# A change to a kernel

A Trainium2 kernel in raw Bass. Each change is traced through the code before it is run; then its result is given, and at the end why.

## The inputs

The reference program's inputs, by name, type and shape:

~~~text
x: float32 [3125, 128]
src: int32 [53125]
dst: int32 [53125]
edge_attr_32: float32 [53125, 32]
L0_gnn_Wq: float32 [128, 128]
L0_gnn_bq: float32 [128]
L0_gnn_Wk: float32 [128, 128]
L0_gnn_bk: float32 [128]
L0_gnn_Wv: float32 [128, 128]
L0_gnn_bv: float32 [128]
L0_gnn_We: float32 [32, 8]
L0_gnn_be: float32 [8]
L0_gnn_Wo: float32 [128, 128]
L0_gnn_bo: float32 [128]
L1_gnn_W: float32 [128, 128]
L1_gnn_b: float32 [128]
~~~

## The kernel

This version passes the check below. Parts that the changes do not touch are left out, as marked.

~~~python
from contextlib import ExitStack
import numpy as np
import concourse.bass as bass
from concourse import mybir
F32 = mybir.dt.float32
BF16 = mybir.dt.bfloat16
F16 = mybir.dt.float16
I32 = mybir.dt.int32
ALU = mybir.AluOpType
ACT = mybir.ActivationFunctionType
AX_X = mybir.AxisListType.X
P = 128
N = 3125
NT = 25
NPAD = NT * P
# ... lines 16 to 18 left out
GROUPS = -(-E // GE)
H = 8
DH = 16
D = 128
EF = 32
C = H * (DH + 1)
HT = H * T
BIG = -1.0e30
EPS_LN = 1e-5
ATANH_MAX = 1.0 - 1e-5
# ... lines 29 to 34 stand in the diff
HALF = 7
TB = CH[2][0]
LASTCUT = 3
TV = T - 2
class Steps:
    def __init__(self, nc, eng, sem, base):
        self.nc, self.eng, self.sem, self.base, self.k = nc, eng, sem, base, 0
    def mark(self, ins):
        self.k += 1
        ins.then_inc(self.sem, 1)
    def sync(self):
        self.eng.wait_ge(self.sem, self.base + self.k)
    def then(self, ins):
        self.mark(ins)
        self.eng.wait_ge(self.sem, self.base + self.k)
# ... lines 50 to 61 left out
ROW0 = [min(max(round((t + 0.5) * P * N / E - W / 2), 0), P - W) for t in range(T)]
# ... lines 63 to 74 left out
def rsqrt(link, y, v, t, meanwhile=None):
    nc_v = link.nc.vector
    def then(ins):
        link.mark(ins)
        if meanwhile:
            meanwhile()
        link.sync()
    then(nc_v.tensor_scalar(y.bitcast(I32), v.bitcast(I32), 1, None, ALU.logical_shift_right))
    then(nc_v.tensor_scalar(y.bitcast(I32), y.bitcast(I32), -1.0, float(0x5F3759DF), ALU.mult, ALU.add))
    for _ in range(3):
        then(nc_v.tensor_tensor(t, y, y, ALU.mult))
        then(nc_v.scalar_tensor_tensor(out=t, in0=t, scalar=-0.5, in1=v, op0=ALU.mult, op1=ALU.mult))
        then(nc_v.scalar_tensor_tensor(out=y, in0=t, scalar=1.5, in1=y, op0=ALU.add, op1=ALU.mult))
def build(nc, x, src_t, dst_t, dst_before, dst_after, dst_first, dst_run, src_run, attr, wqkv, bqkv, we, be, wo, bo, w1t, b1,
# ... lines 89 to 91 left out
    x2_tab = nc.dram_tensor("x2_tab", (NPAD, D + 1), F32, kind="Internal").ap()
# ... lines 93 to 99 left out
    with ExitStack() as ctx:
        def sb(name, shape, dt=F32):
            return ctx.enter_context(nc.sbuf_tensor(name, shape, dt))
        def pb(name, shape, dt=F32):
            return ctx.enter_context(nc.psum_tensor(name, shape, dt))
        def sem(name):
            return ctx.enter_context(nc.semaphore(name))
        ident = sb("ident", [P, P])
# ... lines 108 to 111 left out
        zero_rows = sb("zero_rows", [NPAD - N, D + 1])
        wqkv_s = sb("wqkv_s", [P, 3 * D])
# ... lines 114 to 119 left out
        w1_s = sb("w1_s", [P, D])
# ... lines 121 to 145 left out
        od_s = sb("od_s", [HI, LO])
        oh_hi = sb("oh_hi", [P, 2, HI, T], BF16)
        rep_hi = sb("rep_hi", [P, LO, T], BF16)
# ... lines 149 to 156 stand in the diff
        neg_mean = sb("neg_mean", [P, NT])
        rs_a = sb("rs_a", [P, NT])
        rs_t = sb("rs_t", [P, NT])
        qkv = sb("qkv", [P, 2, PCH, 3 * D])
# ... lines 161 to 184 left out
        fb = sb("fb", [P, H])
        rden = sb("rden", [P, H])
        agn = sb("agn", [P, D])
# ... lines 188 to 196 stand in the diff
        dinv_t = sb("dinv_t", [P, NT])
        sm = sb("sm", [P, 8, NT])
        rat = sb("rat", [P, NT])
        lnv = sb("lnv", [P, NT])
# ... lines 201 to 208 left out
        def place(tile, at, n=DG * T):
# ... lines 210 to 226 left out
        counts = xt[:, :, 0:D]
# ... lines 228 to 248 left out
        ps_s = [pb(f"ps_s{i}", [P, 512]) for i in range(2)]
# ... lines 250 to 265 left out
        s_xin = [sem(f"s_xin{i}") for i in range(NT // PCH)]
# ... lines 267 to 286 left out
        s_hT = sem("s_hT")
        s_qkvp = sem("s_qkvp")
# ... lines 289 to 326 left out
        s_agn = sem("s_agn")
        s_agTp = sem("s_agTp")
        s_agT = sem("s_agT")
# ... lines 330 to 339 stand in the diff
        s_b1d = sem("s_b1d")
        s_hs = sem("s_hs")
        s_hsst = sem("s_hsst")
# ... lines 343 to 345 left out
        s_pad = sem("s_pad")
        s_x2l = [sem(f"s_x2l{i}") for i in range(NT // PCH)]
# ... lines 348 to 376 left out
        (s_n_got, s_n_agn, s_n_agTp, s_n_agT, s_n_o, s_n_x2, s_n_put, s_n_own) = (
            s_xwin[0], s_agn, s_agTp, s_agT, s_o, s_x2, s_x2st, s_dB)
# ... lines 379 to 384 left out
        def node_rows(tab):
            return tab.rearrange("(p n) d -> p n d", n=NT)
        qkv_banks = [ps_q[0], ps_q[1], ps_r, ps_c]
        sum_banks = [ps_r, ps_f]
        count_banks = [ps_q[0], ps_q[1], ps_s[0], ps_s[1], ps_b, ps_c]
        turned = [ps_f, ps_c]
        def h1_of(i):
            bank = [ps_q[0], ps_q[1], ps_s[0], ps_s[1], ps_b, ps_r, turned[1]][i // 4]
            return bank[:, i % 4 * D:(i % 4 + 1) * D]
# ... lines 394 to 399 left out
        def _(sp):
            for c in range(NT // PCH):
                rows = slice(PCH * c, PCH * c + PCH)
                sp.dma_start(xt[:, rows, 0:D], node_rows(x)[:, rows, :]).then_inc(s_xin[c], 16)
                if c == 0:
                    sp.dma_start(ident[:], ident_in).then_inc(s_id, 16)
                if c == 2:
                    sp.dma_start(wqkv_s[:], wqkv).then_inc(s_w, 16)
# ... lines 408 to 421 left out
            for c in range(NT // PCH):
                rows = slice(PCH * c, PCH * c + PCH)
                if c == NT // PCH - 1:
                    sp.wait_ge(s_qkv, PCH * c + LASTCUT)
                    sp.dma_start(node_rows(kv_tab)[:, PCH * c:PCH * c + LASTCUT, :], qkv[:, c % 2, 0:LASTCUT, D:3 * D])\
                        .then_inc(s_kvt[c % 2], 16)
                sp.wait_ge(s_qkv, PCH * (c + 1))
                cut = rows.start + (LASTCUT if c == NT // PCH - 1 else 0)
                sp.dma_start(node_rows(kv_tab)[:, cut:rows.stop, :], qkv[:, c % 2, cut - rows.start:, D:3 * D])\
                    .then_inc(s_kvt[c % 2], 16)
                sp.dma_start(node_rows(q_tab)[:, rows, :], qkv[:, c % 2, :, 0:D]).then_inc(s_tab[c % 2], 16)
# ... lines 433 to 437 left out
            def base_of(g):
                return sp.value_load(base_i[0:1, g:g + 1] if known(g) else base_i[0:1, bass.ds(g, 1)],
                                     min_val=0, max_val=N - P)
# ... lines 441 to 456 left out
            def load_nodes(g, b):
                w = base_of(g)
                if not (known(g) and g < 2):
                    wait_apart(sp, s_x2, 2 * g - 2, (s_base, 1))
                sp.dma_start(xwin[:, b, 0:D], x[bass.ds(w, P), :]).then_inc(s_xwin[b], 16)
            def store_nodes(g, b):
                w = base_of(g)
                wait_apart(sp, s_x2, 2 * g + 2, (s_base, 1))
# ... lines 465 to 470 stand in the diff
                load_dloc(1, 1)
                sp.wait_ge(s_partrow, 2)
                sp.dma_start(line_tab, part_rows[:]).then_inc(s_line_st, 16)
# ... lines 474 to 483 left out
                sp.dma_start(x2_tab[N:NPAD, :], zero_rows[:]).then_inc(s_pad, 16)
# ... lines 485 to 494 left out
                turn(GROUPS - 1, 1, more=False)
                store_nodes(GROUPS - 2, 0)
                sp.wait_ge(s_od, GROUPS)
# ... lines 498 to 506 stand in the diff
                sp.wait_ge(s_partrow, 2)
                sp.wait_ge(s_e_blank, 3)
                for i in range(NT):
                    sp.dma_start(state_tab[P * i:P * i + P, :], e_new).then_inc(s_e_init, 16)
                sp.dma_start(od_tab.rearrange("(p n) o -> p (n o)", n=NT), od_t[:]).then_inc(s_e_init, 16)
# ... lines 512 to 517 left out
                with sp.Fori(0, NT) as n:
                    sp.dma_start(e_old, state_tab[bass.ds(n * P, P), :]).then_inc(s_n_got, 16)
                    sp.dma_start(e_kv[:, 0:D], x[bass.ds(n * P, P), :]).then_inc(s_n_got, 16)
                    wait_apart(sp, s_n_x2, 2 * n + 2, (s_base, 1))
# ... lines 522 to 530 stand in the diff
                rows = slice(PCH * c, PCH * c + PCH)
                sp.wait_ge(s_hs, PCH * (c + 1))
                sp.dma_start(node_rows(hs_tab)[:, rows, :], hs_t[:, rows, :]).then_inc(s_hsst, 16)
            sp.wait_ge(s_dvst, 16)
            def load_window(g, b):
# ... lines 536 to 538 left out
                sp.dma_start(xwin[:, b, 0:D], x2_tab[bass.ds(w, P), 0:D]).then_inc(s_xw1[b], 16)
                sp.dma_start(xwin[:, b, D:D + 1], dinv_tab[bass.ds(w, P), :]).then_inc(s_xw1[b], 16)
            def store_out(g, b):
                w = base_of(g)
                wait_apart(sp, s_y1, g + 1, (s_base, 1))
                if not (known(g) and g == 0):
# ... lines 545 to 550 stand in the diff
                    for b in range(2):
                        store_out(2 * n + b - 2, b)
                        load_window(2 * n + b, b)
                store_out(GROUPS - 2, 0)
                store_out(GROUPS - 1, 1)
                sp.wait_ge(s_yst, 16 * GROUPS)
            with sp.Else():
# ... lines 558 to 561 left out
                def node_tile(n, rows=P):
                    sp.dma_start(e_old[:, 0:D], sum_tab[bass.ds(n * P, P), :]).then_inc(s_n_got1, 16)
                    sp.dma_start(xwin[:, 0, 0:D], x2_tab[bass.ds(n * P, P), 0:D]).then_inc(s_n_got1, 16)
                    sp.dma_start(xwin[:, 0, D:D + 1], dinv_tab[bass.ds(n * P, P), :]).then_inc(s_n_got1, 16)
                    wait_apart(sp, s_n_y1, n + 1, (s_base, 1))
                    sp.dma_start(out[bass.ds(n * P, rows), :], y_out[0:rows, 0, :]).then_inc(s_n_put1, 16)
# ... lines 568 to 570 left out
                node_tile(NT - 1, N - (NT - 1) * P)
        @block.gpsimd
        def _(pool):
# ... lines 574 to 580 left out
            def gather(g, b):
                wait_apart(pool, s_idx, g + 1, (s_pool0, 1))
                for c, (t0, t1) in enumerate(CH):
# ... lines 584 to 599 left out
            with pool.Else():
# ... lines 601 to 604 left out
                with pool.Fori(0, TILES) as k:
                    wait_apart(pool, s_e_idx, 2 * k + 2, (s_pool0, 1))
                    for i, (rows, tab, j) in enumerate(((e_query, q_tab, 0), (e_kv, kv_tab, 1), (e_old, state_tab, 0),
                                                        (e_od[:, 0:1], od_tab, 1))):
                        pool.indirect_dma_start(out=rows, out_offset=None, in_=tab, in_offset=at(j)).then_inc(s_e_got[i], 16)
# ... lines 610 to 613 left out
            pool.wait_ge(s_hsst, 16 * (NT // PCH))
# ... lines 615 to 641 left out
        def _(dve):
# ... lines 643 to 649 left out
            pre.mark(V.memset(c2[:], BIG))
            pre.mark(V.memset(R[:], 0.0))
            pre.mark(V.memset(wv[:], 1.0))
# ... lines 653 to 670 stand in the diff
                    pre.mark(V.bn_stats(st6[:, i, :], xt[:, i, 0:D]))
                pre.sync()
                for i in range(PCH * c, PCH * c + PCH):
                    pre.mark(V.bn_aggr(mv[:, i, :], st6[:, i, :]))
                pre.sync()
                V.tensor_scalar(neg_mean[:, PCH * c:PCH * c + PCH], mv[:, PCH * c:PCH * c + PCH, 0], -1.0, None, ALU.mult)\
                    .then_inc(s_mean, 1)
                if c == 2:
                    dve.wait_ge(s_w, 16 * 2)
                    V.tensor_scalar(wqkv_s[:, 0:D], wqkv_s[:, 0:D], DH ** -0.5, None, ALU.mult).then_inc(s_wq, 1)
                    pre.mark(V.tensor_scalar(bqkv_s[:, 0:D], bqkv_s[:, 0:D], DH ** -0.5, None, ALU.mult))
            pre.then(V.tensor_scalar(ve[:], mv[:, :, 1], EPS_LN, None, ALU.add))
            rsqrt(pre, rs_a[:], ve[:], rs_t[:])
            def qkv_tile(i):
                c = i // PCH
                dve.wait_ge(s_qkvp, i + 1)
                if i % PCH == 0 and c >= 2:
                    dve.wait_ge(s_tab[c % 2], 16 * (c // 2))
                    dve.wait_ge(s_kvt[c % 2], 16 * (c // 2))
                V.scalar_tensor_tensor(out=qkv[:, c % 2, i % PCH, :], in0=qkv_banks[i % 4][:, 0:3 * D], scalar=rs_a[:, i:i + 1],
# ... lines 691 to 699 left out
            def structure(i):
# ... lines 701 to 703 left out
                if i == 3:
                    pre.mark(V.tensor_scalar(base_f[:], first_f[:], float(N - P), None, ALU.min))
                    pre.mark(V.memset(delta[:, 0:1], 0.0))
                if i == 4:
                    V.tensor_copy(base_i[:], base_f[:]).then_inc(s_base, 1)
                    pre.mark(V.tensor_tensor(delta[:, 1:], base_f[:, 1:], base_f[:, :-1], ALU.subtract))
                    pre.mark(V.tensor_tensor(run_row[:], dst_run_i, base_f[:, ::2].unsqueeze(2).to_broadcast([P, DG, T]),
                                             ALU.subtract))
# ... lines 712 to 776 left out
            def edge_one_hots(g, b, ready, t0):
                V.tensor_tensor(S[:, b, t0:T, :], col3(dloc, g)[:, t0:T].unsqueeze(2).to_broadcast([P, T - t0, P]),
                                iota[:].unsqueeze(1).to_broadcast([P, T - t0, P]), ALU.is_equal).then_inc(ready, 1)
# ... lines 780 to 874 left out
            def shifted(g, b, st):
                dve.wait_ge(s_cbT, g + 1)
                st.then(V.tensor_tensor(tmp8[:], mask8(bwd_mask, g), p_c2.unsqueeze(2).to_broadcast([P, H, T]), ALU.add))
                st.then(V.tensor_tensor(tmp8[:], bx[:], tmp8[:], ALU.max))
                V.tensor_tensor(z[:], sc[:], tmp8[:], ALU.subtract).then_inc(s_z, 1)
            def factor(g):
                dve.wait_ge(s_fac, g + 1)
                V.scalar_tensor_tensor(out=facd[:], in0=ident[0:H, 0:H], scalar=fac[:], in1=ident[0:H, 0:H],
                                       op0=ALU.mult, op1=ALU.subtract).then_inc(s_facd, 1)
# ... lines 884 to 889 left out
            def carry(g, b, st):
# ... lines 891 to 894 left out
                st.mark(V.tensor_tensor(R[:, b, 0:C].rearrange("p (h e) -> p h e", h=H),
                                        p_rc[:, 0:C].rearrange("p (h e) -> p h e", h=H),
                                        fb[:].unsqueeze(2).to_broadcast([P, H, DH + 1]), ALU.mult))
# ... lines 898 to 900 left out
            def average(g, b, st):
                dve.wait_ge(s_R, g + 1)
                r3 = R[:, b, 0:C].rearrange("p (h e) -> p h e", h=H)
                st.then(V.tensor_scalar(rden[:].unsqueeze(2), r3[:, :, DH:DH + 1], 1e-10, None, ALU.add))
                st.then(V.reciprocal(rden[:], rden[:]))
                V.tensor_tensor(agn[:].rearrange("p (h d) -> p h d", h=H), r3[:, :, 0:DH],
                                rden[:].unsqueeze(2).to_broadcast([P, H, DH]), ALU.mult).then_inc(s_agn, 1)
            def new_rows(g, b):
                dve.wait_ge(s_o, g + 1)
                dve.wait_ge(s_xwin[b], 16 * ((g - b) // 2 + 1) if known(g) else (g + (2 - b)) * 8)
                if not (known(g) and g < 2):
                    dve.wait_ge(s_x2st, 16 * (g - 1))
                V.tensor_tensor(x2[:, b, 0:D], ps_f[:, D:2 * D], xwin[:, b, 0:D], ALU.add).then_inc(s_x2, 1)
# ... lines 914 to 921 stand in the diff
                if edges:
                    scores(g, b, A, more)
                if edges:
                    scan_partitions(g, b, A)
                if nodes:
                    carry(g - 1, 1 - b, B)
                if edges:
                    backward(g, b, A)
                if nodes:
                    add_sums(g - 1, 1 - b, B)
                if edges:
                    if far:
                        set_idx(g + 2, b, s_idx)
                    scan_partitions_back(g, b, A)
                    shifted(g, b, A)
# ... lines 937 to 939 left out
                if edges:
                    weigh(g, b)
                    first_row(g, A)
# ... lines 943 to 947 left out
                if edges:
                    add_counts(g)
                    factor(g)
                    A.check(NA)
# ... lines 952 to 959 left out
            def edge_tile(k):
# ... lines 961 to 972 left out
                V.tensor_copy(sc_rep, e_sc[:].unsqueeze(2).to_broadcast([P, H, P])).then_inc(s_e_sc, 1)
# ... lines 974 to 979 left out
                V.tensor_tensor(e_exp[:, 0, :], e_old[:, 0:H], e_new[:, 0:H], ALU.subtract).then_inc(s_e_z, 1)
                V.tensor_tensor(e_exp[:, 1, :], e_sc[:], e_new[:, 0:H], ALU.subtract).then_inc(s_e_z, 1)
# ... lines 982 to 985 left out
                V.tensor_copy(w3[:, :, DH:DH + 1], e_exp[:, 1, :].unsqueeze(2)).then_inc(s_e_wv, 1)
                V.tensor_tensor(w3[:, :, 0:DH], e_kv[:, D:2 * D].rearrange("p (h d) -> p h d", h=H),
                                e_exp[:, 1, :].unsqueeze(2).to_broadcast([P, H, DH]), ALU.mult).then_inc(s_e_wv, 1)
# ... lines 989 to 997 left out
            def node_tile(n):
# ... lines 999 to 1003 left out
                V.tensor_tensor(agn[:].rearrange("p (h d) -> p h d", h=H), old3[:, :, 0:DH],
                                rden[:].unsqueeze(2).to_broadcast([P, H, DH]), ALU.mult).then_inc(s_n_agn, 1)
                dve.wait_ge(s_n_o, n + 1)
                V.tensor_tensor(x2[:, 0, 0:D], ps_f[:, D:2 * D], e_kv[:, 0:D], ALU.add).then_inc(s_n_x2, 1)
                V.tensor_copy(x2[:, 0, D:D + 1], e_old[:, H + C:SC]).then_inc(s_n_x2, 1)
                st.check(NN)
            def edge_tile1(k):
# ... lines 1011 to 1013 left out
                V.tensor_scalar(same_dst, ps_s[0][:, 0:P], e_ids[:, 0:1], None, ALU.is_equal).then_inc(s_e_same1, 1)
# ... lines 1015 to 1019 left out
            def node_tile1(n):
                st = Steps(nc, dve, s_n_own1, NN1 * n)
                v_, y_, t_, a_ = [sm1[:, i:i + 1] for i in range(4)]
# ... lines 1023 to 1027 left out
                V.tensor_tensor(nrm[:], ss[:], y_, ALU.mult).then_inc(s_n_norm1, 1)
                dve.wait_ge(s_n_th1, n + 1)
                st.then(V.tensor_scalar(a_, y_, 1e15, th[:], ALU.min, ALU.mult))
                V.scalar_tensor_tensor(out=y_out[:, 0, :], in0=agn[:], scalar=a_, in1=xwin[:, 0, 0:D],
# ... lines 1032 to 1044 left out
            with dve.Else():
# ... lines 1046 to 1050 left out
                V.memset(od_t[:], 0.0).then_inc(s_e_blank, 1)
# ... lines 1052 to 1056 left out
            M_ = Steps(nc, dve, s_dM, 0)
            set_idx(1, 0, s_idx1)
            set_idx(3, 1, s_idx1)
            M_.then(V.tensor_scalar(src_hi, src_run_i[:], -(NT // 2), 1.0 / NT, ALU.add, ALU.mult))
            M_.then(V.tensor_scalar(src_hi, src_hi, ROUND, None, ALU.add))
            M_.then(V.tensor_scalar(src_hi, src_hi, ROUND, None, ALU.subtract))
            M_.then(V.scalar_tensor_tensor(out=src_key, in0=src_hi, scalar=-float(NT), in1=src_run_i[:],
                                           op0=ALU.mult, op1=ALU.add))
            M_.then(V.scalar_tensor_tensor(out=src_key, in0=src_key, scalar=float(W), in1=run_row[:],
                                           op0=ALU.mult, op1=ALU.add))
            for k in range(0, NT * W, P):
# ... lines 1068 to 1094 stand in the diff
            M_.mark(V.tensor_scalar(ser, q_, 1.0 / 9, 1.0 / 7, ALU.mult, ALU.add))
            M_.then(V.reciprocal(t_, t_))
            V.scalar_tensor_tensor(out=rat[:], in0=nc_, scalar=2.0, in1=t_, op0=ALU.mult, op1=ALU.mult).then_inc(s_nc, 1)
            for k in (1.0 / 5, 1.0 / 3, 1.0):
                M_.then(V.tensor_tensor(ser, ser, q_, ALU.mult))
                M_.then(V.tensor_scalar(ser, ser, k, None, ALU.add))
            M_.then(V.tensor_tensor(ser, ser, nc_, ALU.mult))
            dve.wait_ge(s_ln, 1)
            M_.then(V.scalar_tensor_tensor(out=t_, in0=lnv[:], scalar=-0.5, in1=ser, op0=ALU.mult, op1=ALU.add))
# ... lines 1104 to 1110 stand in the diff
                V.scalar_tensor_tensor(out=hs_t[:, i, :], in0=h1_of(i), scalar=a_[:, i:i + 1], in1=b1d[:, i, :],
                                       op0=ALU.mult, op1=ALU.add).then_inc(s_hs, 1)
            V.memset(R[:, 1, :], 0.0).then_inc(s_R1, 1)
            dve.wait_ge(s_hs, NT)
            v_, y_, t_, a_ = [sm1[:, i:i + 1] for i in range(4)]
# ... lines 1116 to 1127 left out
            def out_rows(g, b, more=True, run=None):
                tiles = iter(range(T) if run is not None else ())
                def meanwhile():
                    for t in tiles:
# ... lines 1132 to 1141 left out
                st.mark(V.scalar_tensor_tensor(out=hsq[:, 0, :], in0=agn[:], scalar=1.0, in1=agn[:], op0=ALU.mult,
                                               op1=ALU.mult, accum_out=ss[:]))
                meanwhile()
                st.sync()
                st.mark(V.tensor_scalar(v_, ss[:], 1e-30, None, ALU.max))
                meanwhile()
                st.sync()
                rsqrt(st, y_, v_, t_, meanwhile)
                V.tensor_tensor(nrm[:], ss[:], y_, ALU.mult).then_inc(s_norm1, 1)
# ... lines 1151 to 1187 left out
        def _(act):
            A = nc.scalar
            def centred(i):
                if i % PCH == 0:
                    act.wait_ge(s_mean, i // PCH + 1)
                if i >= 4:
                    act.wait_ge(s_xnT, i - 3)
                A.activation(xn[:, i % 4, :], xt[:, i, 0:D], ACT.Relu, bias=neg_mean[:, i:i + 1]).then_inc(s_xn, 1)
            for i in range(2):
                centred(i)
            for i in range(NT):
                if i + 2 < NT:
                    centred(i + 2)
# ... lines 1201 to 1207 stand in the diff
                if i == 17:
                    act.wait_ge(s_in, 16 * 18)
                    for t in range(T):
                        A.copy(be_r[:, t, :], be_s[:]).then_inc(s_ber, 1)
            def one_hots(g, b, chunks):
                if 0 in chunks and not (known(g) and g < 2):
                    act.wait_ge(s_agg, g - 1)
                for c in chunks:
                    t0, t1 = CH[c]
                    for t in range(t0, t1):
                        A.activation(S[:, b, t, :], iota[:], ACT.Abs, bias=nloc[:, g, t:t + 1] if known(g) else
                                     nloc[:, bass.ds(g, 1), t:t + 1].rearrange("p g t -> p (g t)")).then_inc(s_Sab, 1)
                    act.wait_ge(s_Sab, TA * g + t1)
                    A.activation(S[:, b, t0:t1, :], S[:, b, t0:t1, :], ACT.Relu, bias=1.0, scale=-1.0).then_inc(s_Sa, 1)
            def agg_copy(g):
# ... lines 1223 to 1225 left out
                A.copy(agT[:], ps_f[:, 0:D]).then_inc(s_agT, 1)
            def carry_factor(g):
                act.wait_ge(s_dfac, g + 1)
                A.activation(fac[:], dfac[:], ACT.Exp).then_inc(s_fac, 1)
            def weights(g):
# ... lines 1231 to 1233 left out
                A.activation(wv[:, :, 0:C].rearrange("p t (h e) -> p h t e", e=DH + 1)[:, :, :, DH], z[:], ACT.Exp)\
# ... lines 1235 to 1245 left out
            for h in range(H):
                A.copy(fwd_reset8[:, :, h, :], fwd_reset[:]).then_inc(s_reset8, 1)
                A.copy(bwd_reset8[:, :, h, :], bwd_reset[:, :, ::-1]).then_inc(s_reset8, 1)
# ... lines 1249 to 1258 left out
            with act.Else():
                with act.Fori(0, TILES) as k:
                    wait_apart(act, s_e_z, 2 * k + 2, (s_reset, 2))
                    A.activation(e_exp[:], e_exp[:], ACT.Exp).then_inc(s_e_exp, 1)
# ... lines 1263 to 1278 stand in the diff
            def one_hots1(n, j):
                if not (known(n) and n < 2):
                    act.wait_ge(s_agg1, 2 * n - 2)
                g = 2 * n + 1
                for t0, t1 in CH:
                    for t in range(t0, t1):
                        A.activation(S[:, j, t, :], iota[:], ACT.Abs, bias=nloc[:, g, t:t + 1] if known(g) else
                                     nloc[:, bass.ds(g, 1), t:t + 1].rearrange("p g t -> p (g t)")).then_inc(s_Sab, 1)
                    act.wait_ge(s_Sab, TA * GROUPS + T * n + t1)
                    A.activation(S[:, j, t0:t1, :], S[:, j, t0:t1, :], ACT.Relu, bias=1.0, scale=-1.0).then_inc(s_S1, 1)
            def count_copies(n, banks):
                if 0 in banks and not (known(n) and n == 0):
                    act.wait_ge(s_agg1, 2 * n - 1)
                for k in banks:
                    act.wait_ge(s_cnt, CB * n + k + 1)
                    A.copy(counts[:, :, EB * k:EB * (k + 1)],
# ... lines 1295 to 1313 left out
            with act.Else():
                with act.Fori(0, NT) as n:
                    wait_apart(act, s_n_z1, n + 1, (s_reset, 2))
                    A.activation(hsq[:, 0, :], agn[:], ACT.Square, accum_out=ss[:]).then_inc(s_n_ss1, 1)
                    wait_apart(act, s_n_norm1, n + 1, (s_reset, 2))
                    A.activation(th[:], nrm[:], ACT.Tanh).then_inc(s_n_th1, 1)
        @block.tensor
        def _(pe):
            M = nc.tensor
            pe.wait_ge(s_id, 16)
            def turn_tile(i):
                pe.wait_ge(s_xn, i + 1)
                if i >= 2:
                    pe.wait_ge(s_hT, i - 1)
                M.transpose(ps_s[i % 2][:, 0:D], xn[:, i % 4, :], ident[:]).then_inc(s_xnT, 1)
            turn_tile(0)
            for i in range(NT):
                if i + 1 < NT:
                    turn_tile(i + 1)
                pe.wait_ge(s_hT, i + 1)
                if i == 0:
                    pe.wait_ge(s_w, 16 * 2)
# ... lines 1336 to 1342 stand in the diff
                    M.transpose(ps_b[0:1, 0:P], faults[:], ident[:]).then_inc(s_faultsT, 1)
                if i == 12:
                    pe.wait_ge(s_dloc, 1)
                    for c in range(TILES // DQ):
                        M.transpose(ps_f[0:DQ, c * P:(c + 1) * P],
                                    dloc[:].rearrange("p g t -> p (g t)")[:, c * DQ:(c + 1) * DQ], ident[:]).then_inc(s_dlocT, 1)
            pe.wait_ge(s_part, 1)
            pe.wait_ge(s_orderly, 1)
            M.transpose(ps_b[0:2 * GROUPS, 0:P], part_reset[:].rearrange("p k g -> p (k g)"), ident[:]).then_inc(s_partT, 1)
            def bias(g, b, parts):
                if 0 in parts:
                    if not (known(g) and g == 0):
                        pe.wait_ge(s_sc, g)
                    M.matmul(p_bias, ones_row[:], be_r[:].rearrange("p t h -> p (t h)"), start=True, stop=False)
                    pe.wait_ge(s_attr[b], 32 * ((g - b) // 2 + 1) if known(g) else (g + (2 - b)) * 16)
                for k in parts:
                    r, w = (P, 4 * H) if k < 3 else (EF, H)
                    mm = M.matmul(p_bias[:, 4 * H * k:4 * H * k + w], attr_s[0:r, b, k, :], we4[0:r, 0:w],
# ... lines 1361 to 1363 left out
            def query(g, b, chunks):
                if 0 in chunks:
                    pe.wait_ge(s_qwin[b], 16 * ((g - b) // 2 + 1) if known(g) else (g + (2 - b)) * 8)
                for c in chunks:
# ... lines 1368 to 1372 left out
                    for t in range(t0, t1):
                        mm = M.matmul(ps_q[c % 2][:, (t - t0) * D:(t - t0 + 1) * D], ST[:, b, t, :], qwin[:, b, :],
                                      start=True, stop=True)
                    mm.then_inc(s_qt, 1)
            def turned_front(g):
                pe.wait_ge(s_v1, g + 1)
                M.transpose(p_v1, f1[:, :, T - 1], ident[:]).then_inc(s_v1T, 1)
            def window_sums(g, b, edges=True):
# ... lines 1381 to 1396 left out
                M.matmul(p_fb, isf[:], facd[:], start=True, stop=True).then_inc(s_rc, 1)
            def step(g, b, edges=True, nodes=True, more=True):
# ... lines 1399 to 1404 left out
                if edges:
                    wait_apart(pe, s_cf, g + 1, (s_part, 1))
                    M.transpose(p_c1, c1[:, b, 0:P], ident[0:H, 0:H]).then_inc(s_cfT, 1)
# ... lines 1408 to 1415 left out
                    M.transpose(p_v2, bx[:, :, 0], ident[:]).then_inc(s_v2T, 1)
                    wait_apart(pe, s_cb, g + 1, (s_part, 1))
                    M.transpose(p_c2, c2[:, 1:P + 1], ident[0:H, 0:H]).then_inc(s_cbT, 1)
                if edges and more:
                    query(g + 1, 1 - b, (0,))
                if nodes:
                    pe.wait_ge(s_agn, g)
                    M.transpose(ps_f[:, 0:D], agn[:], ident[:]).then_inc(s_agTp, 1)
# ... lines 1424 to 1426 left out
                if nodes:
                    pe.wait_ge(s_agT, g)
                    if not (known(g) and g == 1):
                        pe.wait_ge(s_x2, 2 * g - 2)
                    M.matmul(ps_f[:, D:2 * D], ones_row[:], bo_s[:], start=True, stop=False)
                    M.matmul(ps_f[:, D:2 * D], agT[:], wo_s[:], start=False, stop=True).then_inc(s_o, 1)
                if edges and more:
                    bias(g + 1, 1 - b, (2, 3))
# ... lines 1435 to 1438 left out
            with pe.If_eq(in_order, 1):
                bias(0, 0, (0, 1, 2, 3))
# ... lines 1441 to 1449 left out
            with pe.Else():
                past = (s_part, 1)
                with pe.Fori(0, TILES) as k:
                    wait_apart(pe, s_e_rep, 2 * k + 2, past)
                    M.transpose(ps_s[0][:, 0:P], dst_rep, ident[:])
                    M.transpose(ps_s[0][:, P:2 * P], src_rep, ident[:]).then_inc(s_e_repT, 1)
                    wait_apart(pe, s_e_attr, 16 * k + 16, past)
                    M.matmul(ps_b[:, 0:H], ones_row[:], be_s[:], start=True, stop=False)
                    M.matmul(ps_b[:, 0:H], e_attr, we4[0:EF, 0:H], start=False, stop=True).then_inc(s_e_bias, 1)
                    wait_apart(pe, s_e_sc, k + 1, past)
                    for h in range(H):
                        mm = M.transpose(ps_q[h // 4][:, h % 4 * P:(h % 4 + 1) * P], sc_rep[:, h, :], ident[:])
                    mm.then_inc(s_e_scT, 1)
                    wait_apart(pe, s_e_wv, 2 * k + 2, past)
                    M.matmul(ps_r[:, 0:C + 1], same_dst, e_wv, start=True, stop=True)
                    M.matmul(ps_r[:, C + 1:C + 2], same_src, e_wv[:, C:C + 1], start=True, stop=True).then_inc(s_e_sum, 1)
                with pe.Fori(0, NT) as n:
                    wait_apart(pe, s_n_agn, n + 1, past)
                    M.transpose(ps_f[:, 0:D], agn[:], ident[:]).then_inc(s_n_agTp, 1)
# ... lines 1469 to 1485 stand in the diff
                for t in range(T):
                    if t % 4 == 0:
                        pe.wait_ge(s_ohr, 2 * T * n + 2 * min(t + 4, T))
                    keys = oh_key(t).rearrange("p (h w) -> p h w", w=W)
                    for k, bank in enumerate(count_banks):
                        if FIRST[k] == t:
                            M.matmul(bank[:, 0:NT * EB], zeros_b[:, 0:P], zeros_b[:, 0:NT * EB], start=True, stop=False)
                        e0, e1 = max(ROW0[t], EB * k), min(ROW0[t] + W, EB * (k + 1))
                        if e0 < e1:
                            mm = M.matmul(bank[:, 0:NT * EB].rearrange("p (h e) -> p h e", e=EB)[:, :, e0 - EB * k:e1 - EB * k],
# ... lines 1496 to 1498 left out
            def carried(g, b):
                pe.wait_ge(s_shift1, g + 1)
                pe.wait_ge(s_R1, g + 1)
                M.matmul(sum_banks[b][:, 0:D], shift[:, b, :], R[:, 1 - b, 0:D], start=False, stop=True).then_inc(s_agg1, 1)
            def counted_sums(n):
# ... lines 1504 to 1506 left out
                for i in range(NT):
                    M.matmul(ps_r[:, 0:D], counts[:, i, :], hs_t[:, i, :], start=(i == 0), stop=False)
                carried(2 * n, 0)
            def gathered_sums(n, j):
                pe.wait_ge(s_S1, NCH * (n + 1))
                pe.wait_ge(s_g1[j], 8 * T * (n + 2 - j))
                for t in range(T):
                    M.matmul(sum_banks[1][:, 0:D], S[:, j, t, :], kv[:, j, t, 0:D], start=(t == 0), stop=False)
# ... lines 1515 to 1530 left out
            with pe.Else():
                with pe.Fori(0, TILES) as k:
                    wait_apart(pe, s_e_rep1, 2 * k + 2, past)
                    M.transpose(ps_s[0][:, 0:P], dst_rep, ident[:]).then_inc(s_e_repT1, 1)
                    wait_apart(pe, s_e_same1, k + 1, past)
                    wait_apart(pe, s_e_got1[0], 16 * k + 16, past)
                    M.matmul(ps_r[:, 0:D], same_dst, e_kv[:, 0:D], start=True, stop=True).then_inc(s_e_sum1, 1)
def kernel(**inputs):
# ... lines 1539 to 1541 left out
    def filled(v, rows, value=0):
# ... lines 1543 to 1552 left out
    before = np.concatenate([np.full(1, -1, np.int32), runs[:-1, T - 1]]).reshape(GROUPS, P).T
    after = np.concatenate([runs[1:, 0], np.full(1, -1, np.int32)]).reshape(GROUPS, P).T
    attr = filled(a["edge_attr_32"], GROUPS * GE).reshape(GROUPS, P, T * EF).transpose(0, 2, 1)
    rows, cols = np.indices((P, P)).astype(np.float32)
# ... lines 1557 to 1580 left out
~~~

## The check

Each version is built for the chip and then run in the instruction-level simulator with its race detector on. The run must end, and the outputs must be finite and agree with the reference within bounds. A version can fail by a data race, a semaphore race, a deadlock, NaN or inf, wrong values, a read of memory that it has not written, or a refusal by the build. The simulator fills memory that was never written with NaN and refuses most reads of bytes that still belong to an earlier tile. The race detector takes semaphore waits and drains, with what follows from them, as order. Queue order serves between TensorE's matmuls and transposes, except in the row-tile case below; on another engine it does not order a compute instruction's write after an earlier compute instruction's read, whatever the distance. It also counts as data races, when nothing orders them, two engines on one PSUM bank and 32-partition quadrant, reads included; two matmuls from different row tiles of one tiling mode into one bank and quadrant; and two Pool instructions in which different Q7 cores both read or both write the same 16 partitions, the cores being counted from each operand's start partition. A wait on an engine's compute instruction covers its earlier compute instructions. Most reads of SBUF or PSUM bytes last written under another tensor's name are refused, padding included.

## Change 1, to the kernel above

~~~diff
--- before.py
+++ after.py
@@ -29,6 +29,11 @@
 SERIES_BELOW = 0.125
 HI, LO = 50, 64
 PCH = 5
+XB = 8
+B1_FIRST = 9
+QUADS = [(4 * k, min(4 * k + 4, NT)) for k in range(-(-NT // 4))]
+LAST_AT = (N - P) // NT
+LAST_IN = NT * (LAST_AT + 1) - (N - P)
 CH = [(0, 4), (4, 8), (8, 12), (12, 13)]
 NCH = len(CH)
 TA = CH[2][1]
@@ -149,8 +154,8 @@
         nloc = sb("nloc", [P, GROUPS, T])
         oh_lo = sb("oh_lo", [P, 2, LO, T], BF16)
         xt = sb("xt", [P, NT, D + 1])
-        xn = sb("xn", [P, 4, D])
-        hT = sb("hT", [P, 2, D])
+        xn = sb("xn", [P, XB, D])
+        hT = sb("hT", [P, 2, 4 * D])
         st6 = sb("st6", [P, NT, 6])
         mv = sb("mv", [P, NT, 2])
         ve = sb("ve", [P, NT])
@@ -188,9 +193,9 @@
         agT = sb("agT", [P, D])
         x2 = sb("x2", [P, 2, D + 1])
         od_t = sb("od_t", [P, NT])
-        v2 = sb("v2", [P, 2, NT])
-        y2 = sb("y2", [P, 2, NT])
-        t2 = sb("t2", [P, 2, NT])
+        v3 = sb("v3", [P, 3, NT])
+        y3 = sb("y3", [P, 3, NT])
+        t3 = sb("t3", [P, 3, NT])
         hsq = sb("hsq", [P, 2, D])
         hsr = sb("hsr", [P, D])
         ss_t = sb("ss_t", [P, NT])
@@ -330,10 +335,13 @@
         s_o = sem("s_o")
         s_x2 = sem("s_x2")
         s_x2st = sem("s_x2st")
+        s_mean2 = sem("s_mean2")
+        s_x2last = sem("s_x2last")
         s_xn2 = sem("s_xn2")
         s_xn2T = sem("s_xn2T")
         s_h2T = sem("s_h2T")
         s_h1 = sem("s_h1")
+        s_ss2 = sem("s_ss2")
         s_nc = sem("s_nc")
         s_ln = sem("s_ln")
         s_dinv = sem("s_dinv")
@@ -465,6 +473,12 @@
                 if not (known(g) and g == 0):
                     wait_apart(sp, s_x2st, 16 * g, (s_base, 1))
                 sp.dma_start(x2_tab[bass.ds(w, P), :], x2[:, b, :]).then_inc(s_x2st, 16)
+            def known_rows():
+                for c in range(NT // PCH):
+                    for p0, p1, n0, n1 in ((0, LAST_AT, PCH * c, PCH * c + PCH),
+                                           (LAST_AT, LAST_AT + 1, PCH * c, min(PCH * c + PCH, NT - LAST_IN)),
+                                           (N // NT, P, PCH * c, PCH * c + PCH)):
+                        sp.dma_start(xt[p0:p1, n0:n1, :], node_rows(x2_tab)[p0:p1, n0:n1, :]).then_inc(s_x2l[c], 16)
             in_order = orderly(sp, (s_base, 1))
             with sp.If_eq(in_order, 1):
                 load_dloc(0, 0)
@@ -498,9 +512,16 @@
                 sp.dma_start(od_tab.rearrange("(h l) o -> h (l o)", l=LO), od_s[:]).then_inc(s_od_st, 16)
                 sp.wait_ge(s_od_st, 16)
                 sp.dma_start(od_t[:], od_tab.rearrange("(p n) o -> p (n o)", n=NT)).then_inc(s_odl, 16)
+                sp.wait_ge(s_x2st, 16 * (GROUPS - 1))
+                sp.wait_ge(s_pad, 16)
+                known_rows()
+                sp.wait_ge(s_x2, 2 * GROUPS)
+                sp.dma_start(xt[LAST_AT:LAST_AT + 1, NT - LAST_IN:NT, :], x2[0:LAST_IN, 1, :].unsqueeze(0))\
+                    .then_inc(s_x2last, 16)
+                for k in range((P - LAST_IN) // NT):
+                    sp.dma_start(xt[LAST_AT + 1 + k:LAST_AT + 2 + k, :, :],
+                                 x2[LAST_IN + NT * k:LAST_IN + NT * (k + 1), 1, :].unsqueeze(0)).then_inc(s_x2last, 16)
                 store_nodes(GROUPS - 1, 1)
-                sp.wait_ge(s_x2st, 16 * GROUPS)
-                sp.wait_ge(s_pad, 16)
             with sp.Else():
                 sp.wait_ge(s_tab[0], 16 * 3)
                 sp.wait_ge(s_tab[1], 16 * 2)
@@ -522,9 +543,12 @@
                     sp.dma_start(x2_tab[bass.ds(n * P, P), :], x2[:, 0, :]).then_inc(s_n_put, 16)
                     wait_apart(sp, s_n_put, 16 * n + 16, (s_base, 1))
                 sp.dma_start(od_t[:], od_tab.rearrange("(p n) o -> p (n o)", n=NT)).then_inc(s_odl, 16)
-            for c in range(NT // PCH):
-                rows = slice(PCH * c, PCH * c + PCH)
-                sp.dma_start(xt[:, rows, :], node_rows(x2_tab)[:, rows, :]).then_inc(s_x2l[c], 16)
+                known_rows()
+                sp.dma_start(xt[LAST_AT:LAST_AT + 1, NT - LAST_IN:NT, :],
+                             node_rows(x2_tab)[LAST_AT:LAST_AT + 1, NT - LAST_IN:NT, :]).then_inc(s_x2last, 16)
+                for k in range((P - LAST_IN) // NT):
+                    sp.dma_start(xt[LAST_AT + 1 + k:LAST_AT + 2 + k, :, :],
+                                 node_rows(x2_tab)[LAST_AT + 1 + k:LAST_AT + 2 + k, :, :]).then_inc(s_x2last, 16)
             sp.wait_ge(s_dinv, 1)
             sp.dma_start(dinv_tab.rearrange("(p n) o -> p (n o)", n=NT), dinv_t[:]).then_inc(s_dvst, 16)
             for c in range(NT // PCH):
@@ -545,6 +569,7 @@
                     wait_apart(sp, s_yst, 16 * g, (s_base, 1))
                 sp.dma_start(out[bass.ds(w, P), :], y_out[:, b, :]).then_inc(s_yst, 16)
             with sp.If_eq(in_order, 1):
+                sp.wait_ge(s_x2st, 16 * GROUPS)
                 load_window(0, 0)
                 load_window(1, 1)
                 with sp.Fori(1, GROUPS // 2) as n:
@@ -653,18 +678,6 @@
             def set_idx(g, b, ready):
                 V.tensor_copy(idx[:, b, :], src_i[:, g, :] if known(g) else
                               src_i[:, bass.ds(g, 1), :].rearrange("p g t -> p (g t)")).then_inc(ready, 1)
-            def stats(st, arrived):
-                for c in range(NT // PCH):
-                    dve.wait_ge(arrived[c], 16)
-                    for i in range(PCH * c, PCH * c + PCH):
-                        st.mark(V.bn_stats(st6[:, i, :], xt[:, i, 0:D]))
-                    if c:
-                        for i in range(PCH * (c - 1), PCH * c):
-                            st.mark(V.bn_aggr(mv[:, i, :], st6[:, i, :]))
-                    st.sync()
-                for i in range(NT - PCH, NT):
-                    st.mark(V.bn_aggr(mv[:, i, :], st6[:, i, :]))
-                st.sync()
             for c in range(NT // PCH):
                 dve.wait_ge(s_xin[c], 16)
                 for i in range(PCH * c, PCH * c + PCH):
@@ -914,8 +927,8 @@
                 V.tensor_copy(x2[:, b, D:D + 1], R[:, b, C:C + 1]).then_inc(s_x2, 1)
             def square_norm(i):
                 dve.wait_ge(s_xn2, i + 1)
-                M_.mark(V.scalar_tensor_tensor(out=hsq[:, i % 2, :], in0=xn[:, i % 4, :], scalar=0.0, in1=xn[:, i % 4, :],
-                                               op0=ALU.max, op1=ALU.mult, accum_out=ss_t[:, i:i + 1]))
+                V.scalar_tensor_tensor(out=hsq[:, i % 2, :], in0=xn[:, i % XB, :], scalar=1.0, in1=xn[:, i % XB, :],
+                                       op0=ALU.mult, op1=ALU.mult, accum_out=ss_t[:, i:i + 1]).then_inc(s_ss2, 1)
             def step(g, b, edges=True, nodes=True, more=True, far=True):
                 A = Steps(nc, dve, s_dA, NA * g)
                 B = Steps(nc, dve, s_dB, NB * (g - 1))
@@ -1068,27 +1081,35 @@
                 w = min(P, NT * W - k)
                 M_.mark(V.tensor_scalar(iota_key[:, k:k + w], iota[:, 0:w], float(k), None, ALU.add))
             M_.then(V.memset(zeros_b, 0.0))
-            stats(M_, s_x2l)
+            dve.wait_ge(s_x2last, 16 * (1 + (P - LAST_IN) // NT))
+            for c in range(NT // PCH):
+                tiles = range(PCH * c, PCH * c + PCH)
+                dve.wait_ge(s_x2l[c], 48)
+                for i in tiles:
+                    M_.mark(V.bn_stats(st6[:, i, :], xt[:, i, 0:D]))
+                M_.sync()
+                for i in tiles:
+                    M_.mark(V.bn_aggr(mv[:, i, :], st6[:, i, :]))
+                M_.sync()
+                V.tensor_scalar(neg_mean[:, PCH * c:PCH * c + PCH], mv[:, PCH * c:PCH * c + PCH, 0], -1.0, None, ALU.mult)\
+                    .then_inc(s_mean2, 1)
+                for i in range(PCH * (c - 1), PCH * c) if c else ():
+                    square_norm(i)
             dve.wait_ge(s_odl, 16)
-            M_.mark(V.tensor_scalar(v2[:, 0, :], mv[:, :, 1], EPS_LN, None, ALU.add))
-            M_.then(V.tensor_tensor(v2[:, 1, :], xt[:, :, D], od_t[:], ALU.add))
-            M_.then(V.tensor_scalar(v2[:, 1, :], v2[:, 1, :], 1.0, None, ALU.max))
-            rsqrt(M_, y2[:], v2[:], t2[:])
-            V.tensor_copy(dinv_t[:], y2[:, 1, :]).then_inc(s_dinv, 1)
-            for i in range(NT):
-                if i >= 4:
-                    dve.wait_ge(s_xn2T, i - 3)
-                V.tensor_scalar(xn[:, i % 4, :], xt[:, i, 0:D], mv[:, i, 0:1], y2[:, 0, i:i + 1],
-                                ALU.subtract, ALU.mult).then_inc(s_xn2, 1)
-                if i:
-                    square_norm(i - 1)
-            square_norm(NT - 1)
-            M_.sync()
+            M_.mark(V.tensor_scalar(v3[:, 0, :], mv[:, :, 1], EPS_LN, None, ALU.add))
+            M_.then(V.tensor_tensor(v3[:, 1, :], xt[:, :, D], od_t[:], ALU.add))
+            M_.mark(V.tensor_scalar(v3[:, 1, :], v3[:, 1, :], 1.0, None, ALU.max))
+            for i in range(NT - PCH, NT):
+                square_norm(i)
+            dve.wait_ge(s_ss2, NT)
+            M_.then(V.tensor_scalar(v3[:, 2, :], ss_t[:], 1e-30, None, ALU.max))
+            rsqrt(M_, y3[:], v3[:], t3[:])
+            V.tensor_copy(dinv_t[:], y3[:, 1, :]).then_inc(s_dinv, 1)
             V.memset(counts[:, :, CB * EB:P], 0.0).then_inc(s_cblank, 1)
-            v_, y_, t_, nc_, q_, ser, at_, a_ = [sm[:, i, :] for i in range(8)]
-            M_.then(V.tensor_scalar(v_, ss_t[:], 1e-30, None, ALU.max))
-            rsqrt(M_, y_, v_, t_)
+            t_, nc_, q_, ser, at_, a_ = [sm[:, i, :] for i in range(6)]
+            y_ = y3[:, 2, :]
             M_.then(V.tensor_tensor(t_, ss_t[:], y_, ALU.mult))
+            M_.then(V.tensor_tensor(t_, t_, y3[:, 0, :], ALU.mult))
             M_.then(V.tensor_scalar(nc_, t_, 1e-15, ATANH_MAX, ALU.max, ALU.min))
             M_.mark(V.tensor_tensor(q_, nc_, nc_, ALU.mult))
             M_.then(V.tensor_scalar(t_, nc_, -1.0, 1.0, ALU.mult, ALU.add))
@@ -1104,7 +1125,7 @@
             M_.then(V.scalar_tensor_tensor(out=t_, in0=nc_, scalar=SERIES_BELOW, in1=t_, op0=ALU.is_lt, op1=ALU.mult))
             M_.then(V.scalar_tensor_tensor(out=at_, in0=lnv[:], scalar=0.5, in1=t_, op0=ALU.mult, op1=ALU.add))
             M_.then(V.tensor_tensor(a_, at_, y_, ALU.mult))
-            M_.then(V.tensor_tensor(a_, a_, y2[:, 1, :], ALU.mult))
+            M_.then(V.tensor_tensor(a_, a_, y3[:, 1, :], ALU.mult))
             dve.wait_ge(s_h1, NT)
             for i in range(NT):
                 dve.wait_ge(s_b1d, i + 1)
@@ -1201,7 +1222,7 @@
                 act.wait_ge(s_xnT, i + 1)
                 if i >= 2:
                     act.wait_ge(s_qkvp, i - 1)
-                A.copy(hT[:, i % 2, :], ps_s[i % 2][:, 0:D]).then_inc(s_hT, 1)
+                A.copy(hT[:, i % 2, 0:D], ps_s[i % 2][:, 0:D]).then_inc(s_hT, 1)
                 if i == 14:
                     act.wait_ge(s_dlocT, TILES // DQ)
                     A.copy(dloc_rows[:].rearrange("q c p -> q (c p)"), ps_f[0:DQ, :]).then_inc(s_dlocrow, 1)
@@ -1263,16 +1284,30 @@
                 with act.Fori(0, NT) as n:
                     wait_apart(act, s_n_agTp, n + 1, (s_reset, 2))
                     A.copy(agT[:], ps_f[:, 0:D]).then_inc(s_n_agT, 1)
+            def centred2(i):
+                if i % PCH == 0:
+                    act.wait_ge(s_mean2, i // PCH + 1)
+                if i >= XB:
+                    act.wait_ge(s_xn2T, i - XB + 1)
+                    act.wait_ge(s_ss2, i - XB + 1)
+                A.activation(xn[:, i % XB, :], xt[:, i, 0:D], ACT.Relu, bias=neg_mean[:, i:i + 1]).then_inc(s_xn2, 1)
+            for i in range(QUADS[0][1]):
+                centred2(i)
+            for k, quad in enumerate(QUADS):
+                if k + 1 < len(QUADS):
+                    for i in range(*QUADS[k + 1]):
+                        centred2(i)
+                act.wait_ge(s_xn2T, quad[1])
+                if k >= 2:
+                    act.wait_ge(s_h1, QUADS[k - 2][1])
+                w = (quad[1] - quad[0]) * D
+                A.copy(hT[:, k % 2, 0:w], turned[k % 2][:, 0:w]).then_inc(s_h2T, 1)
+            act.wait_ge(s_dinv, 1)
             for i in range(NT):
-                act.wait_ge(s_xn2T, i + 1)
-                if i >= 2:
-                    act.wait_ge(s_h1, i - 1)
-                A.activation(hT[:, i % 2, :], turned[i % 2][:, 0:D], ACT.Relu).then_inc(s_h2T, 1)
-                if i == 0:
-                    act.wait_ge(s_dinv, 1)
                 A.activation(b1d[:, i, :], b1_s[:], ACT.Copy, scale=dinv_t[:, i:i + 1]).then_inc(s_b1d, 1)
-            act.wait_ge(s_nc, 1)
-            A.activation(lnv[:], rat[:], ACT.Ln, bias=1.0).then_inc(s_ln, 1)
+                if i == B1_FIRST - 1:
+                    act.wait_ge(s_nc, 1)
+                    A.activation(lnv[:], rat[:], ACT.Ln, bias=1.0).then_inc(s_ln, 1)
             def norm_part(g):
                 act.wait_ge(s_norm1, g + 1)
                 A.activation(th[:], nrm[:], ACT.Tanh).then_inc(s_th1, 1)
@@ -1336,7 +1371,7 @@
                     pe.wait_ge(s_wq, 1)
                 if i >= 4:
                     pe.wait_ge(s_qkv, i - 3)
-                M.matmul(qkv_banks[i % 4][:, 0:3 * D], hT[:, i % 2, :], wqkv_s[:], start=True, stop=True).then_inc(s_qkvp, 1)
+                M.matmul(qkv_banks[i % 4][:, 0:3 * D], hT[:, i % 2, 0:D], wqkv_s[:], start=True, stop=True).then_inc(s_qkvp, 1)
                 if i == 15:
                     pe.wait_ge(s_in, 16 * 18)
                     pe.wait_ge(s_faults, 1)
@@ -1469,17 +1504,19 @@
                     wait_apart(pe, s_n_agT, n + 1, past)
                     M.matmul(ps_f[:, D:2 * D], ones_row[:], bo_s[:], start=True, stop=False)
                     M.matmul(ps_f[:, D:2 * D], agT[:], wo_s[:], start=False, stop=True).then_inc(s_n_o, 1)
-            def turn_node(i):
-                pe.wait_ge(s_xn2, i + 1)
-                if i >= 2:
-                    pe.wait_ge(s_h2T, i - 1)
-                M.transpose(turned[i % 2][:, 0:D], xn[:, i % 4, :], ident[:]).then_inc(s_xn2T, 1)
-            turn_node(0)
-            for i in range(NT):
-                if i + 1 < NT:
-                    turn_node(i + 1)
-                pe.wait_ge(s_h2T, i + 1)
-                M.matmul(h1_of(i), hT[:, i % 2, :], w1_s[:], start=True, stop=True).then_inc(s_h1, 1)
+            def turn_nodes(k):
+                if k >= 2:
+                    pe.wait_ge(s_h2T, k - 1)
+                for i in range(*QUADS[k]):
+                    pe.wait_ge(s_xn2, i + 1)
+                    M.transpose(turned[k % 2][:, i % 4 * D:(i % 4 + 1) * D], xn[:, i % XB, :], ident[:]).then_inc(s_xn2T, 1)
+            turn_nodes(0)
+            for k, quad in enumerate(QUADS):
+                if k + 1 < len(QUADS):
+                    turn_nodes(k + 1)
+                pe.wait_ge(s_h2T, k + 1)
+                for i in range(*quad):
+                    M.matmul(h1_of(i), hT[:, k % 2, i % 4 * D:(i % 4 + 1) * D], w1_s[:], start=True, stop=True).then_inc(s_h1, 1)
             def count(n):
                 if not (known(n) and n == 0):
                     pe.wait_ge(s_cntc, CB * n)
~~~

### Trace

1. The diff, in order.
- Constants XB=8, B1_FIRST=9, QUADS (7 quads, the last only tile 24), LAST_AT, LAST_IN.
- xn gets 8 slots, hT two slots of 512 columns. v2/y2/t2 become v3/y3/t3 with three rows.
- New semaphores s_mean2, s_x2last, s_ss2.
- SP: `known_rows`, direct x2 to xt DMAs, and the full s_x2st wait moved to `load_window`.
- DVE: `stats` removed; chunk loop with neg_mean; `square_norm` signals s_ss2; one rsqrt for three rows.
- ACT: `centred2`, quad copies, Ln placed inside the b1d loop.
- PE: `turn_nodes`, four transposes per bank in ps_f/ps_c; h1 matmuls by quad.

2. Row arithmetic. N-P=2997, LAST_AT=2997//25=119, LAST_IN=25*120-2997=3. Partition 119 holds nodes 2975 to 2999. `known_rows` loads partitions 0:119 fully, partition 119 with n below 22 (nodes to 2996), and partitions 125:128 (pad). For c=4 the middle DMA covers 20:22, which is not empty. Each chunk has three DMAs, so `s_x2l[c], 48` is the full count. The rest is nodes 2997 to 3124: x2 rows 0:3 to partition 119, then 125 rows as five DMAs to partitions 120 to 124. Six DMAs give 96, and the DVE wait is 16*(1+125//25)=96. All of xt is written once.

3. Does known_rows race with the last store? It follows `sp.wait_ge(s_x2st, 16 * (GROUPS - 1))` and the s_pad wait. Only GROUPS-1 stores have been issued, so the count means all landed. The last store writes rows from base; at base 2997 it is disjoint from rows below 2997 and from the pad. base_f is clamped to N-P, and a last window ending at node 3124 must have base 2997. The test behind `in_order` is left out, but full coverage by windows needs this value.

4. Is the x2 source legal? `x2[0:LAST_IN, 1, :].unsqueeze(0)` has shape [1,3,129], with the partition step in dim 1 behind a dim of size 1. The Trainium skill's DMA page warns that an SBUF-side pattern takes the partition from dim 0 and mis-addresses later partition steps. It also chooses engines by the slowest non-size-1 dim. If the unit dim is dropped, the source leads with its three partitions and the destination is one partition's run, shapes agreeing. The printed lines do not settle whether it is dropped; this stays an open risk. Data is ready: `sp.wait_ge(s_x2, 2 * GROUPS)` covers both writes of the last group, slot 1.

5. Else path. The loop's last `wait_apart(sp, s_n_put, 16 * n + 16` lands every x2_tab row, 25*128=3200, pad included. The same six s_x2last DMAs follow. The later wait for s_x2st moved into the in-order arm, before `load_window(0, 0)`, the first of the window loads. Closed.

6. xn slots. centred2(8) writes slot 0 after `s_xn2T >= 1` and `s_ss2 >= 1`, so transpose 0 and square 0 have read it. centred2(24) needs 17 of each. Against the first use, ACT already waited `s_xnT, i + 1` up to 25.

7. Deadlock? ACT issues tiles 0 to 7, needing s_mean2 of 2; DVE signals that in chunk 1 before its squares 0 to 4. Tiles 8 and 9 need s_ss2 up to 2; tiles 10 and 11 need mean2=3, from chunk 2, after squares 0 to 4. Squares 5 to 9 need tiles to 9. In the middle, tiles 16 to 19 need s_ss2 up to 12; squares 10 to 14 need tile 14, already issued in quad 3. Tile 24 needs s_ss2 of 17; squares 15 to 19 need tile 19. PE writes quad 1 before h1 of quad 0, and waits s_h2T 1 before reusing ps_f. Every wait has an earlier source.

8. PSUM and hT. ACT reads ps_f after s_xn2T=4 while PE writes ps_c. turn_nodes(2) waits s_h2T>=1. The hT copy at k=2 waits s_h1>=4. h1_of(24) lies in ps_c, last used by quad 5; its matmul waits s_h2T>=7, after both copies. DVE's old ps_f reads precede neg_mean, which precedes PE's first turn through s_mean2 and s_xn2. No two engines meet on a bank.

9. hsq. square_norm(i) and square_norm(i-2) both write `hsq[:, i % 2, :]`. Earlier, s_xn2 came from DVE itself, so the wait at i covered the square two back; now it comes from ACT. Is sq0 against sq2 a race? Nothing reads hsq here, so it is write after write on one engine, with sq1 between. The VectorE page describes the next op starting after the pipe empties, and the detector's stated exclusion is a write after a read. Between chunks M_.sync orders the earlier squares. ss_t columns are distinct, and `dve.wait_ge(s_ss2, NT)` covers them. The pair inside a chunk lacks a semaphore edge, so some risk remains, the smaller for the intervening op.

10. Other DVE hazards. mv is synced before neg_mean reads it. v3[:,1] max is only marked, but the `then` on v3[:,2] waits for it before rsqrt. The counts memset aliases xt; ACT's reads ended by s_xn2=25, and ACT's later writes to counts follow its s_dinv wait. The od_t load is awaited before v3.

11. Values. relu(x-mean) lacks the factor rs. ss and h1 are unscaled; t_ = sqrt(ss) times y3[:,0] restores the norm. a_ = atanh times y3[:,2], and h1/norm is invariant to rs. In the in-order arm pad rows give h1=0 with finite y. Correct.

12. Ln sits after b1d tile 8 and waits s_nc, which needs no b1d; DVE waits s_ln before s_b1d. No cycle.

13. The counts, slots and algebra agree. Open are the unit-dim source in step 4 and the hsq pair in step 9; neither is a certain failure from the printed lines. The riskiest new access is the direct x2 to xt copy, ordered by the s_x2 wait and read after s_x2last of 96. The forecast is a pass, with a data race on hsq as the next candidate.

Verdict before the run: it passes the check (chance of passing: 58 in 100).

### Result

The version was refused by the build.

~~~text
ValueError: I-528: neuron-cc cannot compile the DMA traced at kernel.py:519. Its source access pattern on x2 is [[1, 1], [258, 3], [1, 129]] ([step, count] in elements, after Bass reshaped it to match the other side), starting at element 129. Dim 0 has a step of 1, but dim 0 on SB visits partitions, which are 258 elements apart in this tensor. To stay inside one partition, make that partition dim 0 with a count of 1 and put the steps in later dims, for example tile[p : p + 1, :].rearrange("o (a b) -> o a b", b=...). To visit several partitions, step a multiple of 258 elements, or issue one DMA for each step of dim 0.
  line 1616, in kernel: r = _run(nc, [{f"in_{k}": v for k, v in ins.items()}], core_ids=[0])
~~~

## Trying a fix

Step 4 found this: in `x2[0:LAST_IN, 1, :].unsqueeze(0)` the added unit dim stayed as `[1, 1]`, pushing the partition pattern `[258, 3]` into dim 1. The five 25-row copies share it. One DMA per row, as the message offers, keeps the direct route; both arms must then post 128 completions.

~~~diff
--- before.py
+++ after.py
@@ -480,4 +480,8 @@
                                            (N // NT, P, PCH * c, PCH * c + PCH)):
                         sp.dma_start(xt[p0:p1, n0:n1, :], node_rows(x2_tab)[p0:p1, n0:n1, :]).then_inc(s_x2l[c], 16)
+            def last_rows(row):
+                for j in range(P):
+                    p, n = divmod(N - P + j, NT)
+                    sp.dma_start(xt[p:p + 1, n, :], row(j)).then_inc(s_x2last, 16)
             in_order = orderly(sp, (s_base, 1))
             with sp.If_eq(in_order, 1):
@@ -517,9 +521,5 @@
                 known_rows()
                 sp.wait_ge(s_x2, 2 * GROUPS)
-                sp.dma_start(xt[LAST_AT:LAST_AT + 1, NT - LAST_IN:NT, :], x2[0:LAST_IN, 1, :].unsqueeze(0))\
-                    .then_inc(s_x2last, 16)
-                for k in range((P - LAST_IN) // NT):
-                    sp.dma_start(xt[LAST_AT + 1 + k:LAST_AT + 2 + k, :, :],
-                                 x2[LAST_IN + NT * k:LAST_IN + NT * (k + 1), 1, :].unsqueeze(0)).then_inc(s_x2last, 16)
+                last_rows(lambda j: x2[j:j + 1, 1, :])
                 store_nodes(GROUPS - 1, 1)
             with sp.Else():
@@ -545,9 +545,5 @@
                 sp.dma_start(od_t[:], od_tab.rearrange("(p n) o -> p (n o)", n=NT)).then_inc(s_odl, 16)
                 known_rows()
-                sp.dma_start(xt[LAST_AT:LAST_AT + 1, NT - LAST_IN:NT, :],
-                             node_rows(x2_tab)[LAST_AT:LAST_AT + 1, NT - LAST_IN:NT, :]).then_inc(s_x2last, 16)
-                for k in range((P - LAST_IN) // NT):
-                    sp.dma_start(xt[LAST_AT + 1 + k:LAST_AT + 2 + k, :, :],
-                                 node_rows(x2_tab)[LAST_AT + 1 + k:LAST_AT + 2 + k, :, :]).then_inc(s_x2last, 16)
+                last_rows(lambda j: x2_tab[N - P + j:N - P + j + 1, :])
             sp.wait_ge(s_dinv, 1)
             sp.dma_start(dinv_tab.rearrange("(p n) o -> p (n o)", n=NT), dinv_t[:]).then_inc(s_dvst, 16)
@@ -1082,5 +1078,5 @@
                 M_.mark(V.tensor_scalar(iota_key[:, k:k + w], iota[:, 0:w], float(k), None, ALU.add))
             M_.then(V.memset(zeros_b, 0.0))
-            dve.wait_ge(s_x2last, 16 * (1 + (P - LAST_IN) // NT))
+            dve.wait_ge(s_x2last, 16 * P)
             for c in range(NT // PCH):
                 tiles = range(PCH * c, PCH * c + PCH)
~~~

Each source now has one partition in dim 0 and 129 contiguous elements, as has each destination. Rows 0 to 127 map to nodes 2997 to 3124, so nothing is missed, and both arms post 2048, which the DVE wait expects. New risks are the 128 small DMAs and the large count. The refused build hid the simulator run: the unsynchronised `hsq` writes two squares apart may still be reported. A pass is somewhat more likely. Chance of passing: 62 in 100.

The patched version failed with a data race.

~~~text
RaceCondition: Single-core race (core 0)
WRITE(hsq) without proper synchronization with prior op WRITE(hsq) which is DVE instruction #1507, but this WRITE is only synchronized with DVE instructions through #1505.
Prior Instruction I-2853 : DVE TensorScalarPtr wait:S[s_xn2]>=1 out=[dt.float32@hsq_set:[[256, 128], [1, 128]], dt.float32@ss_t_set:[[25, 128], [1, 1]]] in=[dt.float32@xn_set:[[1024, 128], [1, 128]], 1, dt.float32@xn_set:[[1024, 128], [1, 128]]] op0=AluOpType.mult reverse0=False op1=AluOpType.mult reverse1=False apply_transpose=False is_tensor_scalar_addr=False is_scalar_tensor_tensor=True is_tensor_tensor_scan=False negate_second_output=False  update:S[s_ss2]++1
[cut]
~~~

### A second try, on top of the first

The build now accepts the copies, so the first fault is gone; the race it hid, weighed in step 9, shows. The prior instruction waits for `s_xn2` of 1 and increments `s_ss2`: it is `square_norm(0)`, DVE #1507. The reported write, whose own text is cut, is by the slots `square_norm(2)`: both write `hsq[:, 0, :]`, with square 1 between. Its known order ends at #1505. Before the change `s_xn2` was incremented by DVE, so the wait for tile i also proved square i-2 or older work of the same slot complete. Now ACT increments it, which proves nothing about squares within a chunk; `M_.sync()` helps only between chunks. Square i must therefore wait for square i-2, that is `s_ss2` of i-1. In `square_norm` this covers every chunk and the tail loop.

~~~diff
--- before.py
+++ after.py
@@ -924,4 +924,6 @@
             def square_norm(i):
                 dve.wait_ge(s_xn2, i + 1)
+                if i >= 2:
+                    dve.wait_ge(s_ss2, i - 1)
                 V.scalar_tensor_tensor(out=hsq[:, i % 2, :], in0=xn[:, i % XB, :], scalar=1.0, in1=xn[:, i % XB, :],
                                        op0=ALU.mult, op1=ALU.mult, accum_out=ss_t[:, i:i + 1]).then_inc(s_ss2, 1)
~~~

Squares post `s_ss2` in order on one engine, so a count of i-1 proves squares 0 to i-2 complete, and square i may reuse the slot. The awaited square is always earlier in DVE's program, so no deadlock is added. After the last square the existing wait for NT guards later writes of `hsq`. What remains is a later fault that this race hid, in the quad pipeline or the row copies; a pass is likely. Chance of passing: 80 in 100.

The patched version passed the check.

The run confirms the added wait together with the row copies in the simulator; the patched version was not run on a chip. It cures both faults for the check. No printed line reads what the squares write to `hsq`, so the added wait is shown to mend what the detector reports, not a wrong value. From `if i >= 2`, square i may overlap only its predecessor; at a chunk's first square `M_.sync()` already gives that order. Given up are the grouped copies: 128 DMAs replace six in each arm. In the `Else` arm each source is a row of `x2_tab` in DRAM, not a partition as the first try says of every source; that arm was changed only so that both arms post the count that DVE awaits. No run tested the `Else` hunk alone, so it is not proven.

## Why change 1 failed

The rule comes from the message: dim 0 of an SBUF pattern visits partitions. The Trainium skill's DMA page has the kindred rule that the partition comes from dim 0 only, but says that a pattern stepping partitions in a later dim builds. Before the change `xt` was loaded from `node_rows(x2_tab)`, a DRAM source.

The second rule is the detector's: two DVE writes to the same bytes need a wait or a drain that orders them.

On a chip. The build refuses this version, so no program exists and nothing reaches a chip.

The trace in hindsight. Step 4 reached the right line and the right skill row, then left it open: "The printed lines do not settle whether it is dropped". `unsqueeze(0)` writes that dim explicitly; taken as written, it puts the partition step in dim 1, against which the page's row already speaks. Step 13 then said of it and the hsq pair that "neither is a certain failure", and ranked hsq as the next candidate, though both were faults and step 4's stopped the build first.

Step 9 found the pair on `hsq[:, i % 2, :]` and its missing semaphore edge, but called the risk "the smaller for the intervening op". The second run names square 0 as the prior write; the text of the later write is cut, and by the slots it is square 2. The intervening square gave the detector no order. That the stated exclusion names a write after a read did not make write after write safe. The patched version orders each square after the one two back. The counts of step 2, 3 + 125 rows in six DMAs and 96, recount correctly.

To carry over. When a DMA flattens several SBUF partitions into one partition's row, write out the source as [step, count] pairs: a leading unit dim from `unsqueeze(0)` moves the partition step out of dim 0, which the message's rule refuses. When a semaphore's producer moves to another engine, check again which reuse of a scratch slot the old wait ordered.
